# A change to a kernel

A Trainium2 kernel in raw Bass for eight cores. Each change is traced through the code before it is run; then its result is given, and at the end why.

## The inputs

The reference program's inputs, by name, type and shape, before any split over the cores:

~~~text
x: float32 [2, 1024, 256]
cond_1024: float32 [2, 256]
L0_cond_W: float32 [512, 512]
L0_cond_W_b: float32 [512]
L0_cond_U: float32 [512, 256]
L0_cond_U_b: float32 [256]
L0_attn_Wq: float32 [1024, 128]
L0_attn_Wk: float32 [256, 128]
L0_attn_Wv: float32 [256, 128]
L0_attn_Wo: float32 [256, 1024]
L0_attn_q_phase_angle: float32 [16]
L0_attn_alibi_log_slopes: float32 [16]
L0_cond2_W1: float32 [256, 256]
L0_cond2_b1: float32 [256]
L0_cond2_W2: float32 [256, 256]
L0_cond2_b2: float32 [256]
L0_ffn_Wg: float32 [8, 256]
L0_ffn_bg: float32 [8]
L0_ffn_W1: float32 [8, 64, 256]
L0_ffn_W2: float32 [8, 256, 64]
~~~

## The kernel

This version passes the check below. Parts that the changes do not touch are left out, as marked.

~~~python
from contextlib import ExitStack
import concourse.bass as bass
import numpy as np
from concourse import mybir
F32 = mybir.dt.float32
F16 = mybir.dt.float16
U32 = mybir.dt.uint32
I32 = mybir.dt.int32
ACT = mybir.ActivationFunctionType
ALU = mybir.AluOpType
AX = mybir.AxisListType
P = 128
B, T, D = 2, 1024, 256
CORES = 8
STRIPES = CORES // B
ROWS = T // STRIPES
KT = D // P
G3 = 3 * D
GT = G3 // P
WSCALE = 64.0
STEPS = 16
CHUNKS = T // STEPS
QUAD = 4
WARM = 4
AGREE = 2.0 ** -18
HEADS, GROUPS, HD = 16, 4, 64
REP = HEADS // GROUPS
INNER = HEADS * HD
IC = INNER // P
NB = T // P
KEY_CHUNKS = P // STEPS
QW = P // STRIPES
HALF_T = T // 2
SCORE_SCALE = HD ** -0.5
POS_SCALE = 16.0
PEAK_SCALE = 32.0
MASKED, MASK_STEP = -60000.0, 32.0
RING = 4
LAG = 3
ROUND = 1.5 * 2.0 ** 23
TURN = (6.28125, 0.0019340515136718750, 2 * np.pi - 6.28125 - 0.0019340515136718750)
PI_BELOW = 3.1415925
EXPERTS, RANK = 8, 64
ER = EXPERTS * RANK
MT = ER // P
QB = ROWS // P
FFN_SCALE = 2.0
TOK, POS = 0, 1
class Kept:
    pass
def build(nc, ins, out):
    with ExitStack() as ctx:
        def sb(name, shape, dt=F32):
            return ctx.enter_context(nc.sbuf_tensor(name, shape, dt))
# ... lines 55 to 82 left out
            attention_phase(nc, phase, ctx, out, kept)
def gru_phase(nc, ctx, sems, ins, kept):
    def sb(name, shape, dt=F32):
        return ctx.enter_context(nc.sbuf_tensor(name, shape, dt))
    def sem(name):
        return sems.enter_context(nc.semaphore(name))
    w_hi, w_lo = sb("w_hi", [P, 2 * KT, G3], F16), sb("w_lo", [P, 2 * KT, G3], F16)
    bias = sb("bias", [P, GT])
    scaled_bias = sb("scaled_bias", [P, GT])
    h0T = sb("h0T", [P, KT])
    xp_hi, xp_lo = sb("xp_hi", [P, GT, STEPS, CHUNKS], F16), sb("xp_lo", [P, GT, STEPS, CHUNKS], F16)
    wide = [P, KT, CHUNKS]
    starts = [sb(f"start{i}", wide) for i in range(4)]
    h32 = [sb(f"h32_{i}", wide) for i in range(2)]
    rh32, rh_hi, rh_lo = sb("rh32", wide), sb("rh_hi", wide, F16), sb("rh_lo", wide, F16)
    uh32, uh_hi, uh_lo = sb("uh32", wide), sb("uh_hi", wide, F16), sb("uh_lo", wide, F16)
    t32, t_hi, t_lo = sb("t32", wide), sb("t_hi", wide, F16), sb("t_lo", wide, F16)
    r_gate = sb("r_gate", wide)
    u_gate, u_not = [sb(f"u_gate{i}", wide) for i in range(2)], [sb(f"u_not{i}", wide) for i in range(2)]
    decay, miss, move = sb("decay", wide), sb("miss", wide), sb("move", wide)
    miss_sq = sb("miss_sq", [P, KT, CHUNKS - 1])
    worst = sb("worst", [P, 1])
    apart = sb("apart", [P, 1])
    ones = sb("ones", [P, 1])
    unsettled = sb("unsettled", [1, 1], I32)
    table_out = sb("table_out", [P, 1])
    angle, whole_turns = sb("angle", [P, HEADS]), sb("whole_turns", [P, HEADS])
    sin, half_sin, cos = sb("sin", [P, HEADS]), sb("half_sin", [P, HEADS]), sb("cos", [P, HEADS])
    slope, slope_rest = sb("slope", [P, HEADS]), sb("slope_rest", [P, HEADS])
    slope_part = sb("slope_part", [P, 3, HEADS], F16)
    wq_raw = sb("wq_raw", [P, HEADS, HD // 2, 2])
    wq_turned = sb("wq_turned", [P, HEADS, HD // 2, 2])
    even, odd = sb("even", [P, HEADS // 2, HD // 2]), sb("odd", [P, HEADS // 2, HD // 2])
    key_rows, ident_in_time, mask_q_in_time = sb("key_rows", [P, T], F16), sb("ident_in_time", [P, P], F16), sb("mask_q_in_time", [P, P], F16)
    wkv_raw = sb("wkv_raw", [P, 2, GROUPS * HD])
    c_bias = sb("c_bias", [P, 2, KT])
    c_sum, c_sig, c_h = sb("c_sum", [P, KT]), sb("c_sig", [P, KT]), sb("c_h", [P, KT])
# ... lines 120 to 123 left out
    banks = [ctx.enter_context(nc.psum_tensor(f"gru_bank{i}", [P, 512], F32)) for i in range(8)]
    r_bank, u_bank, c_bank, cand_bank, side_bank = banks[0:2], banks[2:4], banks[4:6], banks[6], banks[7]
    cand = cand_bank[:, 0:KT * CHUNKS].rearrange("p (k j) -> p k j", k=KT)
    x_in = [sem(f"x_in{c}") for c in range(2)]
# ... lines 128 to 137 left out
    start_set = sem("start_set")
    t_hi_set, t_lo_set, uh_hi_set, uh_lo_set = sem("t_hi_set"), sem("t_lo_set"), sem("uh_hi_set"), sem("uh_lo_set")
    rh_hi_set, rh_lo_set = sem("rh_hi_set"), sem("rh_lo_set")
    r_sum, u_sum, c_sum_set = sem("r_sum"), sem("u_sum"), sem("c_sum_set")
    r_set, u_set, c_set = sem("r_set"), sem("u_set"), sem("c_set")
    rh32_set, uh32_set, t32_set, h32_set = sem("rh32_set"), sem("uh32_set"), sem("t32_set"), sem("h32_set")
    decay_set = sem("decay_set")
    hist_hi_set, hist_lo_set = sem("hist_hi_set"), sem("hist_lo_set")
    moved, compared, counted = sem("moved"), sem("compared"), sem("counted")
    verdict = {name: sem(f"verdict_{name}") for name in ("pe", "act", "dve", "pool")}
    W_PARTS = (slice(0, 2 * D), slice(2 * D, G3))
    units = [(c, m) for c in range(2) for m in range(GT)]
    HALF_STEPS, HALF_CHUNKS = STEPS // 2, CHUNKS // 2
    R, U, C = 0, 1, 2
    LAYER_AT = 3
# ... lines 153 to 156 left out
    TURNED = 2
# ... lines 158 to 161 left out
    def in_blocks(state):
        return state.rearrange("p k (b j) -> p k b j", j=KEY_CHUNKS)
    def by_head(a, n):
        return a.rearrange("p (h a) -> p h a", a=1).broadcast_to((a.shape[0], a.shape[1], n))
    def sums(bank, l):
        return bank[(l // QUAD) % 2][:, :].rearrange("p (m q j) -> p m q j", m=KT, q=QUAD)[:, :, l % QUAD, :]
    def until_settled(engine, name, one_pass):
# ... lines 169 to 181 left out
    TABLES, REST, COND, LATE, KEYS = 16 * 2, 16 * 7, 16 * 2, 16 * 5, 16 * 3
# ... lines 183 to 220 left out
    def _(pool):
        G = nc.gpsimd
        done = 0
        def step(op):
            nonlocal done
            op.then_inc(prepared, 1)
            done += 1
            pool.wait_ge(prepared, done)
# ... lines 229 to 235 left out
        pool.wait_ge(bias_in, 16)
        G.tensor_scalar(scaled_bias[:, :], bias[:, :], WSCALE, None, ALU.mult).then_inc(bias_set, 1)
        step(G.memset(ones[:, :], 1.0))
        def x_high(c):
            pool.wait_ge(x_in[c], 16)
            at = slice(HALF_CHUNKS * c, HALF_CHUNKS * (c + 1))
            for k in range(KT):
                G.tensor_copy(xT_hi[:, k, :, at], xT[:, k, HALF_T * c:HALF_T * (c + 1)].rearrange("p (j l) -> p l j", l=STEPS)).then_inc(x_hi_set[c], 1)
# ... lines 244 to 248 left out
        def by_key(to, of):
            blocks = of.shape[1] // P
            step(G.tensor_copy(to.rearrange("p (b l j) -> p b l j", b=blocks, l=STEPS), of.rearrange("p (b j l) -> p b l j", b=blocks, l=STEPS)))
        def keys():
            pool.wait_ge(keys_in, KEYS)
            by_key(kept.ident_by_key[:, :], ident_in_time[:, :])
            by_key(kept.mask_q[:, :], mask_q_in_time[:, :])
            for g in range(GROUPS):
                by_key(kept.k_a[64:P, g, :], key_rows[64:P, :])
        def rotation():
            pool.wait_ge(wq_in, 16)
            for n in range(2):
                half = slice(HEADS // 2 * n, HEADS // 2 * (n + 1))
                raw, cos_w, sin_w = wq_raw[:, half, :, :], by_head(cos[:, half], HD // 2), by_head(sin[:, half], HD // 2)
                for x, first, second, op in ((0, cos_w, sin_w, ALU.subtract), (1, sin_w, cos_w, ALU.add)):
                    step(G.tensor_tensor(even[:, :, :], raw[:, :, :, 0], first, ALU.mult))
                    step(G.tensor_tensor(odd[:, :, :], raw[:, :, :, 1], second, ALU.mult))
                    step(G.tensor_tensor(wq_turned[:, half, :, x], even[:, :, :], odd[:, :, :], op))
                pool.sem_inc(rotated, 1)
# ... lines 268 to 297 left out
        def history():
            for q in range(STEPS):
                pool.wait_ge(hist_hi_set, q + 1)
                G.tensor_tensor(kept.hist_lo[:, :, :, q, :], in_blocks(h32[q % 2][:, :, :]), kept.hist_hi[:, :, :, q, :], ALU.subtract).then_inc(hist_lo_set, 1)
            pool.sem_inc(hist_hi_set, -STEPS)
# ... lines 303 to 305 left out
    def _(act):
        A = nc.scalar.activation
# ... lines 308 to 312 left out
        def weights_high(n, part):
            at = W_PARTS[part]
            act.wait_ge(w_in[n][part], 16)
            for k in range(KT * n, KT * (n + 1)):
                A(w_hi[:, k, at], w_raw[:, k, at], ACT.Copy, scale=WSCALE).then_inc(w_hi_set, 1)
        def x_high(c):
            act.wait_ge(x_in[c], 16)
            at = slice(HALF_CHUNKS * c, HALF_CHUNKS * (c + 1))
            for k in range(KT):
                A(xT_hi[:, k, :, at], xT[:, k, HALF_T * c:HALF_T * (c + 1)].rearrange("p (j l) -> p l j", l=STEPS), ACT.Copy).then_inc(x_hi_set[c], 1)
        act.wait_ge(angles_set, 1)
        A(sin[:, :], angle[:, :], ACT.Sin)
        A(half_sin[:, :], angle[:, :], ACT.Sin, scale=0.5).then_inc(sines_set, 1)
        act.wait_ge(slope_in, 16)
        A(slope[64:67, :], slope[64:67, :], ACT.Exp).then_inc(slope_exp_set, 1)
        act.wait_ge(bias_set, 1)
        A(table_out[:, :], scaled_bias[:, 0:1], ACT.Sigmoid)
        weights_high(0, 0)
        x_high(0)
# ... lines 332 to 338 left out
        def preparation():
            for j, (raw, hi, _) in enumerate(early):
                if j == 0:
                    act.wait_ge(tables_in, TABLES)
                if j >= TURNED:
                    act.wait_ge(rotated, j - TURNED + 1)
                A(hi, raw, ACT.Copy, scale=WSCALE)
                yield
                A(raw, raw, ACT.Copy, scale=WSCALE).then_inc(part_hi_set, 1)
                yield
            act.wait_ge(late_in, LATE)
            for raw, hi in late:
                A(hi, raw, ACT.Copy, scale=WSCALE)
                yield
                A(raw, raw, ACT.Copy, scale=WSCALE)
                yield
        def layer(n, to):
            if n == 0:
                act.wait_ge(small_in, 16)
            act.wait_ge(layer_sums, n + 1)
            for m in range(KT):
                if n == 0:
                    A(c_sum[:, m:m + 1], side_bank[:, m:m + 1], ACT.Identity, bias=c_bias[:, n, m:m + 1])
                last = A(to[:, m:m + 1], side_bank[:, m:m + 1], ACT.Sigmoid, bias=c_bias[:, n, m:m + 1])
            last.then_inc(layer_act, 1)
        def keep(q):
            act.wait_ge(h32_set, q + 1)
            A(kept.hist_hi[:, :, :, q, :], in_blocks(h32[q % 2][:, :, :]), ACT.Copy).then_inc(hist_hi_set, 1)
        def from_zero(l):
            act.wait_ge(u_sum, 1)
            A(u_not[0][:, :, :], sums(u_bank, l), ACT.Sigmoid, scale=-1 / WSCALE)
            act.wait_ge(c_sum_set, 1)
            A(cand, sums(c_bank, l), ACT.Tanh, scale=1 / WSCALE).then_inc(c_set, 1)
        def one_pass(first=0, beside=None, layers=None, kept_too=False):
            count, cold = STEPS - first, int(first > 0)
            if cold:
                from_zero(first)
            for q in range(cold, count):
                l = first + q
                act.wait_ge(r_sum, q + 1 - cold)
                A(r_gate[:, :, :], sums(r_bank, l), ACT.Sigmoid, scale=1 / WSCALE).then_inc(r_set, 1)
                act.wait_ge(u_sum, q + 1)
                A(u_not[q % 2][:, :, :], sums(u_bank, l), ACT.Sigmoid, scale=-1 / WSCALE)
                A(u_gate[q % 2][:, :, :], sums(u_bank, l), ACT.Sigmoid, scale=1 / WSCALE).then_inc(u_set, 1)
                act.wait_ge(c_sum_set, q + 1)
                A(cand, sums(c_bank, l), ACT.Tanh, scale=1 / WSCALE).then_inc(c_set, 1)
                if kept_too and q:
                    keep(q - 1)
                if beside is not None:
                    next(beside, None)
                if layers and q in layers:
                    layer(*layers[q])
            if kept_too:
                keep(count - 1)
            act.sem_inc(r_sum, cold - count)
            for counted_up in (u_sum, c_sum_set):
                act.sem_inc(counted_up, -count)
        work = preparation()
        one_pass(STEPS - WARM, work)
        one_pass(0, work)
        one_pass(0, work, {LAYER_AT + 5: (0, c_sig), LAYER_AT + 10: (1, kept.gate)})
        one_pass(0, work)
# ... lines 401 to 405 left out
    def _(dve):
        V = nc.vector
        def weights_low(n, part):
            at = W_PARTS[part]
            for k in range(KT * n, KT * (n + 1)):
                dve.wait_ge(w_hi_set, 2 * KT * n + KT * part + k % KT + 1)
                V.scalar_tensor_tensor(out=w_lo[:, k, at], in0=w_raw[:, k, at], scalar=WSCALE, in1=w_hi[:, k, at],
                                       op0=ALU.mult, op1=ALU.subtract).then_inc(w_split, 1)
        def x_low(c):
            for k in range(KT):
                dve.wait_ge(x_hi_set[c], k + 1)
                at = slice(HALF_CHUNKS * c, HALF_CHUNKS * (c + 1))
                V.tensor_tensor(xT_lo[:, k, :, at], xT[:, k, HALF_T * c:HALF_T * (c + 1)].rearrange("p (j l) -> p l j", l=STEPS),
                                xT_hi[:, k, :, at], ALU.subtract).then_inc(x_split, 1)
# ... lines 420 to 433 left out
            dve.wait_ge(xp_hi_set, n + 1)
            at = slice(HALF_STEPS * c, HALF_STEPS * (c + 1))
            V.scalar_tensor_tensor(out=xp_lo[:, m, at, :].rearrange("p l j -> p (l j)"), in0=banks[n % 8][:, :],
                                   scalar=scaled_bias[:, m:m + 1], in1=xp_hi[:, m, at, :].rearrange("p l j -> p (l j)"),
                                   op0=ALU.add, op1=ALU.subtract).then_inc(xp_split, 1)
        dve.wait_ge(start_set, 1)
        def warm_up():
            last = WARM - 1
            dve.wait_ge(c_set, 1)
            V.tensor_tensor(t_hi[:, :, :], cand, u_not[0][:, :, :], ALU.mult).then_inc(t_hi_set, 1)
            V.tensor_tensor(h32[0][:, :, :], cand, u_not[0][:, :, :], ALU.mult).then_inc(h32_set, 1)
            for q in range(1, WARM):
                before = h32[(q - 1) % 2][:, :, :]
                dve.wait_ge(h32_set, q)
                dve.wait_ge(r_set, q)
                V.tensor_tensor(rh_hi[:, :, :], r_gate[:, :, :], before, ALU.mult).then_inc(rh_hi_set, 1)
                dve.wait_ge(u_set, q)
                if q < last:
                    V.tensor_tensor(uh_hi[:, :, :], u_gate[q % 2][:, :, :], before, ALU.mult).then_inc(uh_hi_set, 1)
                V.tensor_tensor(uh32[:, :, :], u_gate[q % 2][:, :, :], before, ALU.mult).then_inc(uh32_set, 1)
                if q == last:
                    V.tensor_copy(t_hi[:, :, 0], h0T[:, :])
                dve.wait_ge(c_set, q + 1)
                if q < last:
                    V.tensor_tensor(t_hi[:, :, :], cand, u_not[q % 2][:, :, :], ALU.mult).then_inc(t_hi_set, 1)
                V.tensor_tensor(t32[:, :, :], cand, u_not[q % 2][:, :, :], ALU.mult).then_inc(t32_set, 1)
                dve.wait_ge(uh32_set, q)
                dve.wait_ge(t32_set, q)
                if q < last:
                    V.tensor_tensor(h32[q % 2][:, :, :], t32[:, :, :], uh32[:, :, :], ALU.add).then_inc(h32_set, 1)
            V.tensor_tensor(t_hi[:, :, 1:CHUNKS], t32[:, :, 0:CHUNKS - 1], uh32[:, :, 0:CHUNKS - 1], ALU.add).then_inc(t_hi_set, 1)
            V.tensor_tensor(starts[0][:, :, 1:CHUNKS], t32[:, :, 0:CHUNKS - 1], uh32[:, :, 0:CHUNKS - 1], ALU.add).then_inc(start_set, 1)
            dve.sem_inc(c_set, -WARM)
            for counted_up in (r_set, u_set, uh32_set, t32_set, h32_set):
                dve.sem_inc(counted_up, 1 - WARM)
            dve.wait_ge(start_set, 2)
        def steps(start, precise, with_decay=True, kept_too=False):
            last = STEPS - 1
            for q in range(STEPS):
                before = h32[(q - 1) % 2][:, :, :] if q else start[:, :, :]
                if q:
                    dve.wait_ge(h32_set, q)
                dve.wait_ge(r_set, q + 1)
                V.tensor_tensor(rh_hi[:, :, :], r_gate[:, :, :], before, ALU.mult).then_inc(rh_hi_set, 1)
                if precise:
                    V.tensor_tensor(rh32[:, :, :], r_gate[:, :, :], before, ALU.mult).then_inc(rh32_set, 1)
                    dve.wait_ge(rh32_set, q + 1)
                    V.tensor_tensor(rh_lo[:, :, :], rh32[:, :, :], rh_hi[:, :, :], ALU.subtract).then_inc(rh_lo_set, 1)
                dve.wait_ge(u_set, q + 1)
                if q < last:
                    V.tensor_tensor(uh_hi[:, :, :], u_gate[q % 2][:, :, :], before, ALU.mult).then_inc(uh_hi_set, 1)
                V.tensor_tensor(uh32[:, :, :], u_gate[q % 2][:, :, :], before, ALU.mult).then_inc(uh32_set, 1)
                if precise and q < last:
                    dve.wait_ge(uh32_set, q + 1)
                    V.tensor_tensor(uh_lo[:, :, :], uh32[:, :, :], uh_hi[:, :, :], ALU.subtract).then_inc(uh_lo_set, 1)
                if with_decay and q:
                    if q > 1:
                        dve.wait_ge(decay_set, q - 1)
                    V.tensor_tensor(decay[:, :, :], decay[:, :, :] if q > 1 else u_gate[0][:, :, :], u_gate[q % 2][:, :, :], ALU.mult).then_inc(decay_set, 1)
                dve.wait_ge(c_set, q + 1)
                not_u = u_not[q % 2][:, :, :]
                if q < last:
                    V.tensor_tensor(t_hi[:, :, :], cand, not_u, ALU.mult).then_inc(t_hi_set, 1)
                V.tensor_tensor(t32[:, :, :], cand, not_u, ALU.mult).then_inc(t32_set, 1)
                dve.wait_ge(uh32_set, q + 1)
                dve.wait_ge(t32_set, q + 1)
                if precise and q < last:
                    V.tensor_tensor(t_lo[:, :, :], t32[:, :, :], t_hi[:, :, :], ALU.subtract).then_inc(t_lo_set, 1)
                if kept_too and q >= 2:
                    dve.wait_ge(hist_lo_set, q - 1)
                V.tensor_tensor(h32[q % 2][:, :, :], t32[:, :, :], uh32[:, :, :], ALU.add).then_inc(h32_set, 1)
            dve.wait_ge(h32_set, STEPS)
        def take_off(precise):
            for counted_up in (r_set, u_set, c_set, h32_set, uh32_set, t32_set):
                dve.sem_inc(counted_up, -STEPS)
            if precise:
                dve.sem_inc(rh32_set, -STEPS)
        ends = h32[(STEPS - 1) % 2]
        moves = 0
        def correct(was, now, precise):
            nonlocal moves
            V.tensor_tensor(miss[:, :, 0:CHUNKS - 1], ends[:, :, 0:CHUNKS - 1], was[:, :, 1:CHUNKS], ALU.subtract).then_inc(moved, 1)
            dve.wait_ge(decay_set, STEPS - 1)
            dve.wait_ge(moved, moves + 1)
            for k in range(KT):
                V.tensor_tensor_scan(move[:, k, 1:CHUNKS], decay[:, k, 0:CHUNKS - 1], miss[:, k, 0:CHUNKS - 1], 0.0, ALU.mult, ALU.add).then_inc(moved, 1)
            dve.wait_ge(moved, moves + 1 + KT)
            V.tensor_tensor(t_hi[:, :, :], was[:, :, :], move[:, :, :], ALU.add).then_inc(t_hi_set, 1)
            V.tensor_tensor(now[:, :, :], was[:, :, :], move[:, :, :], ALU.add).then_inc(moved, 1)
            moves += 2 + KT
            dve.wait_ge(moved, moves)
            if precise:
                V.tensor_tensor(t_lo[:, :, :], now[:, :, :], t_hi[:, :, :], ALU.subtract).then_inc(t_lo_set, 1)
            dve.sem_inc(decay_set, 1 - STEPS)
        def compare():
            V.tensor_tensor(miss[:, :, 0:CHUNKS - 1], ends[:, :, 0:CHUNKS - 1], starts[-1][:, :, 1:CHUNKS], ALU.subtract).then_inc(compared, 1)
            dve.wait_ge(compared, 1)
            V.tensor_tensor(miss_sq[:, :, :], miss[:, :, 0:CHUNKS - 1], miss[:, :, 0:CHUNKS - 1], ALU.mult).then_inc(compared, 1)
            dve.wait_ge(compared, 2)
            V.tensor_reduce(worst[:, :], miss_sq[:, :, :].rearrange("p k j -> p (k j)"), AX.X, ALU.max).then_inc(compared, 1)
            dve.wait_ge(compared, 3)
            V.tensor_scalar(apart[:, :], worst[:, :], AGREE ** 2, None, ALU.is_gt).then_inc(counted, 1)
            dve.sem_inc(compared, -3)
        def conclude():
            dve.wait_ge(hist_lo_set, STEPS)
            dve.sem_inc(hist_lo_set, -STEPS)
            take_off(True)
            dve.wait_ge(verdict["dve"], 1)
            dve.sem_inc(verdict["dve"], -1)
            V.tensor_copy(unsettled[:, :], side_bank[0:1, 0:1]).then_inc(verdict["dve"], 1)
            dve.wait_ge(verdict["dve"], 1)
            for name in ("pe", "act", "pool"):
                dve.sem_inc(verdict[name], 1)
        def last_pass():
            steps(starts[-1], True, with_decay=False, kept_too=True)
            compare()
            conclude()
        def again():
            V.tensor_copy(starts[-1][:, :, 1:CHUNKS], ends[:, :, 0:CHUNKS - 1]).then_inc(compared, 1)
            dve.wait_ge(compared, 1)
            V.tensor_copy(t_hi[:, :, :], starts[-1][:, :, :]).then_inc(compared, 1)
            dve.wait_ge(compared, 2)
            dve.sem_inc(compared, -2)
            V.tensor_tensor(t_lo[:, :, :], starts[-1][:, :, :], t_hi[:, :, :], ALU.subtract).then_inc(t_lo_set, 1)
            dve.sem_inc(t_hi_set, 1)
            last_pass()
        warm_up()
        for i, (precise, next_precise) in enumerate(((False, False), (False, True), (True, True))):
            steps(starts[i], precise)
            take_off(precise)
            correct(starts[i], starts[i + 1], next_precise)
        last_pass()
        until_settled(dve, "dve", again)
    @block.tensor
    def _(pe):
        MM = nc.tensor.matmul
        def keep_warm(count):
            for _ in range(count):
                MM(banks[0][0:HD, 0:GROUPS * HD], kept.v_hi[:, 0, 0, HD:2 * HD], kept.v_hi[:, 0, :, HD:2 * HD], start=True, stop=True)
        pe.wait_ge(warm_set, 1)
        pe.wait_ge(x_in[0], 16)
        keep_warm(24)
        for n, (c, m) in enumerate(units):
            if n >= 8:
                pe.wait_ge(xp_split, n - 7)
            cols, at = slice(P * m, P * (m + 1)), slice(HALF_STEPS * c, HALF_STEPS * (c + 1))
            for half in x_hi_set:
                pe.wait_ge(half, KT)
            for i, (w, x) in enumerate(((w_hi, xT_hi), (w_lo, xT_hi), (w_hi, xT_lo))):
                for k in range(KT):
                    pe.wait_ge(w_split if i == 1 else w_hi_set, KT * (m >= 2 * KT) + k + 1)
                    if i == 2:
                        pe.wait_ge(x_split, 2 * KT)
                    mm = MM(banks[n % 8][:, :], w[:, k, cols], x[:, k, at, :].rearrange("p l j -> p (l j)"), start=(k == 0 and i == 0), stop=(k == KT - 1 and i == 2))
            mm.then_inc(xp_sums, 1)
        pe.wait_ge(w_hi_set, 4 * KT)
        pe.wait_ge(w_split, 4 * KT)
        pe.wait_ge(ident_in, 32)
        pe.wait_ge(xp_split, len(units))
        def input_parts(quad, inputs):
            for g, bank in enumerate((r_bank, u_bank, c_bank)):
                for m in range(KT):
                    for i, xp in enumerate(inputs):
                        yield MM(bank[quad % 2][:, 256 * m:256 * (m + 1)], kept.ident16[:, :], xp[:, KT * g + m, QUAD * quad:QUAD * (quad + 1), :],
                                 start=(m == 0 and i == 0), stop=True, skip_group_check=True)
        def products(bank, l, g, of, weights):
            dst = sums(bank, l)
            for k in range(KT):
                for w in weights:
                    for m in range(KT):
                        mm = MM(dst[:, m, :], w[:, KT + k, g * D + m * P:g * D + (m + 1) * P], of[:, k, :],
                                start=False, stop=True, skip_group_check=True)
            return mm
        def take(work, count):
            for _, _mm in zip(range(count), work):
                pass
        def one_pass(precise, inputs=(xp_hi, xp_lo), first=0, beside=iter(())):
            both = (w_hi, w_lo) if precise else (w_hi,)
            count, cold = STEPS - first, int(first > 0)
            share = -(-KT * GT // 2 * len(inputs) // QUAD)
            for n, mm in enumerate(input_parts(first // QUAD, inputs)):
                if cold and n == 2 * KT * len(inputs) - 1:
                    mm.then_inc(u_sum, 1)
            if cold:
                mm.then_inc(c_sum_set, 1)
            ahead = iter(())
            for q in range(cold, count):
                l = first + q
                if l % QUAD == 0:
                    ahead = input_parts(l // QUAD + 1, inputs) if l + QUAD < STEPS else iter(())
                if q > cold:
                    pe.wait_ge(uh_hi_set, q - cold)
                    products(r_bank, l, R, uh_hi, both)
                    products(u_bank, l, U, uh_hi, both)
                    if precise:
                        pe.wait_ge(uh_lo_set, q)
                        products(r_bank, l, R, uh_lo, (w_hi,))
                        products(u_bank, l, U, uh_lo, (w_hi,))
                pe.wait_ge(t_hi_set, q + 1 - cold)
                mm = products(r_bank, l, R, t_hi, both)
# ... lines 634 to 636 left out
                mm.then_inc(r_sum, 1)
                mm = products(u_bank, l, U, t_hi, both)
                if precise:
                    mm = products(u_bank, l, U, t_lo, (w_hi,))
                mm.then_inc(u_sum, 1)
                take(ahead, share // 2)
# ... lines 643 to 651 left out
            pe.sem_inc(rh_hi_set, cold - count)
            pe.sem_inc(uh_hi_set, 1 + cold - count)
            if precise:
                for counted_up in (t_lo_set, rh_lo_set):
                    pe.sem_inc(counted_up, -count)
                pe.sem_inc(uh_lo_set, 1 - count)
        def layers():
            for _ in range(LAYER_AT):
                yield
            for n, (w, rhs) in enumerate(((c1T, h0T), (c2T, c_h))):
                if n == 0:
                    pe.wait_ge(cond_in, COND)
                    pe.wait_ge(h0_in, 16)
                else:
                    yield
                    pe.wait_ge(layer_h, 1)
                for m in range(KT):
                    for k in range(KT):
                        mm = MM(side_bank[:, m:m + 1], w[:, k, P * m:P * (m + 1)], rhs[:, k:k + 1],
                                start=(m == 0 and k == 0), stop=True, skip_group_check=True)
                        if m == k == KT - 1:
                            mm.then_inc(layer_sums, 1)
                        yield
        def check():
            pe.wait_ge(counted, 1)
            pe.sem_inc(counted, -1)
            MM(side_bank[0:1, 0:1], apart[:, :], ones[:, :], start=True, stop=True).then_inc(verdict["dve"], 1)
        def last_pass():
            one_pass(True)
            check()
# ... lines 682 to 685 left out
        one_pass(True)
        keep_warm(8)
        check()
        keep_warm(8)
        until_settled(pe, "pe", last_pass)
def attention_phase(nc, ctx, sems, out, kept):
    def sb(name, shape, dt=F32):
        return ctx.enter_context(nc.sbuf_tensor(name, shape, dt))
    def sem(name):
        return sems.enter_context(nc.semaphore(f"att_{name}"))
# ... lines 696 to 717 left out
    LOW_ROW = 32
# ... lines 719 to 723 left out
    banks = [ctx.enter_context(nc.psum_tensor(f"att_bank{i}", [P, 512], F32)) for i in range(8)]
# ... lines 725 to 727 left out
    def by_tile(bank, tiles):
        return bank[:, 0:P * tiles].rearrange("p (m q) -> p m q", m=tiles)
    mine_sums, mine_set = sem("mine_sums"), sem("mine_set")
    late_split = sem("late_split")
    LATE_PARTS = 1 + IC + 2 * KT + MT
# ... lines 733 to 744 left out
    HALF_NB = NB // 2
    tiles = [(g, half, kb) for g in range(GROUPS) for half in range(2) for kb in range(HALF_NB * (half + 1))]
    PER_GROUP = len(tiles) // GROUPS
    sides = [("k", 0, 0), ("q", 0, 0), ("k", 0, 1), ("v", 0, 0), ("v", 1, 0), ("q", 1, 0), ("v", 2, 0), ("v", 3, 0),
             ("k", 1, 0), ("k", 1, 1), ("q", 2, 0), ("q", 3, 0)]
    AHEAD = 4
    SIDE_AT = {0: 4, 2: 5, 4: 6, 5: 7, 7: 8, 8: 9, 10: 10, PER_GROUP + 8: 11}
    SIDE_AT_TILE = {j: t for t, j in SIDE_AT.items()}
    SIDE_BANK = [4, 5, 6, 7, 5, 6, 7, 6, 7, 6, 7, 4]
    PARTS = {"k": 2, "q": 2, "v": 1}
    parts_before = [sum(PARTS[kind] for kind, _, _ in sides[:j]) for j in range(len(sides) + 1)]
    copies_before = [sum(kind != "v" for kind, _, _ in sides[:j]) for j in range(len(sides) + 1)]
    def bank_before(j):
        return max((i for i in range(j) if SIDE_BANK[i] == SIDE_BANK[j]), default=None)
    def needs(g, half):
        return max([sides.index(("k", g // 2, c)) for c in range(half + 1)] + [sides.index(("q", g, 0))])
    maxima = [(g, qb, c) for g in range(GROUPS) for qb in range(NB) for c in range(qb // HALF_NB + 1)]
    PER_MAX = 3 * HALF_NB
# ... lines 763 to 769 left out
    for g in range(1, GROUPS):
        beside[PER_GROUP * (g - 1) + (9 if g == 1 else 8)].append(("row", 2 * g))
        beside[PER_GROUP * g + 2].append(("row", 2 * g + 1))
    turns = before_tiles + [op for ops in beside for op in ops]
    HALF_USED = [HALF_NB, PER_GROUP]
    def max_width(i):
        _, qb, c = maxima[i]
        return min(HALF_T, P * (qb + 1 - HALF_NB * c))
    def first_block(t):
        _, half, kb = tiles[t]
        return max(0, kb - HALF_NB * half)
    def tile_view(buffer, t):
        return buffer[:, 0:P * (HALF_NB - first_block(t))]
    def head_view(bank):
        return bank.rearrange("p (b h i) -> p h b i", b=HALF_NB, h=REP)
    def block_view(columns):
        return columns.rearrange("p (b i) -> p b i", i=QW)
    FIRST_PACK, SECOND_PACK, FIRST_HIGH, SECOND_HIGH, FIRST_LOW, SECOND_LOW = 6, 2, 1, 8, 2, 9
    block = ctx.enter_context(nc.Block())
    @block.sync
    def _(sp):
        for q in range(QB):
            sp.wait_ge(out_set, q + 1)
            sp.dma_start(out.rearrange("(m p) t -> p m t", p=P)[:, :, P * q:P * (q + 1)], outT[:, :, P * q:P * (q + 1)]).then_inc(stored, 16)
        sp.wait_ge(stored, 16 * QB)
    @block.gpsimd
    def _(pool):
        G = nc.gpsimd
        def outputs_low(g, half):
            at = slice(P * half, P * (half + 1))
            pool.wait_ge(att_hi_set, 2 * g + half + 1)
            G.tensor_tensor(att_lo[:, 2 * g:2 * g + 2, at], att[:, 2 * g:2 * g + 2, at], att_hi[:, 2 * g:2 * g + 2, at], ALU.subtract
                            ).then_inc(att_split, 1)
        def low_parts():
            parts = [(kept.wg_raw, kept.wg_hi, kept.wg_lo, slice(0, KT), slice(0, EXPERTS))]
            parts += [(kept.wo_raw, kept.woT_hi, kept.woT_lo, slice(c, c + 1), slice(0, D)) for c in range(IC)]
            parts += [(kept.w1_raw, kept.w1_hi, kept.w1_lo, slice(k, k + 1), slice(256 * n, 256 * (n + 1))) for k in range(KT) for n in range(2)]
            parts += [(kept.w2_raw, kept.w2T_hi, kept.w2T_lo, slice(m, m + 1), slice(0, D)) for m in range(MT)]
            for raw, hi, lo, row, at in parts:
                yield G.tensor_tensor(lo[:, row, at], raw[:, row, at], hi[:, row, at], ALU.subtract).then_inc(late_split, 1)
        LATE_FROM = 8
        late = low_parts()
        for t in range(len(tiles)):
# ... lines 813 to 816 left out
            G.tensor_tensor(tile_view(probs_lo[r], t), tile_view(probs[r], t), tile_view(probs_hi[r], t), ALU.subtract
                            ).then_inc(probs_split, 1)
            if g and n in (FIRST_LOW, SECOND_LOW):
                outputs_low(g - 1, (FIRST_LOW, SECOND_LOW).index(n))
            elif t >= LATE_FROM:
# ... lines 822 to 825 left out
    def _(act):
        A = nc.scalar.activation
        A(table_out[:, :], ident[:, 0:1], ACT.Exp)
        def side_high(j):
# ... lines 830 to 832 left out
            if kind == "v":
                A(v_hi[:, 2 * n:2 * n + 2, :, 0:HD], bank[:, :].rearrange("p (a g d) -> p a g d", a=2, g=GROUPS), ACT.Copy,
                  scale=1 / WSCALE).then_inc(side_hi, 1)
            else:
                for e in range(2):
                    rows = bank[HD * e:HD * (e + 1), :]
                    if kind == "k":
                        A(k_a[0:HD, 2 * n + e, HALF_T * c:HALF_T * (c + 1)], rows, ACT.Copy, scale=1 / WSCALE).then_inc(side_hi, 1)
                    else:
                        A(q_a[0:HD, n, :, e:REP:2, :], rows.rearrange("p (b a i) -> p b a i", a=2, b=NB), ACT.Copy,
                          scale=1 / WSCALE).then_inc(side_hi, 1)
        def row(i):
            g, half = divmod(i, 2)
            act.wait_ge(row_turned, i + 1)
            A(q_a[96:97, g, HALF_NB * half:HALF_NB * (half + 1), :, :].rearrange("p b h i -> p (b h i)"),
              m_bank[turns.index(("row", i)) % 2][0:1, :], ACT.Copy).then_inc(row_set, 1)
        def pack(g, half):
            act.wait_ge(probs_used, PER_GROUP * g + HALF_USED[half])
            if g:
                act.wait_ge(share_set, 2 * (2 * (g - 1) + half + 1))
            for b in range(2):
                A(prob_sums[half][HD * b:HD * (b + 1), :, :].rearrange("p e (c i) -> p e c i", i=QW),
                  head_view(o_bank[g % 2][half][HD:P, :])[:, 2 * b:2 * b + 2, :, :], ACT.Copy).then_inc(sums_packed, 1)
        def outputs_high(g, half):
            at = slice(P * half, P * (half + 1))
            act.wait_ge(att_set, 4 * (2 * g + half + 1))
            A(att_hi[:, 2 * g:2 * g + 2, at], att[:, 2 * g:2 * g + 2, at], ACT.Copy).then_inc(att_hi_set, 1)
# ... lines 860 to 862 left out
        for t in range(len(tiles)):
# ... lines 864 to 867 left out
            tile = tile_view(s_bank[t % 2], t)
            A(tile_view(probs[r], t), tile, ACT.Exp, scale=SCORE_SCALE)
            A(tile_view(probs_hi[r], t), tile, ACT.Exp, scale=SCORE_SCALE).then_inc(probs_set, 1)
            if t in SIDE_AT:
                side_high(SIDE_AT[t])
            if g and n == SECOND_PACK:
                pack(g - 1, 1)
            if g and n in (FIRST_HIGH, SECOND_HIGH):
                outputs_high(g - 1, (FIRST_HIGH, SECOND_HIGH).index(n))
            if n == FIRST_PACK:
# ... lines 878 to 885 left out
        def hidden_of(q):
            act.wait_ge(h_sums, q + 1)
            A(hidden[:, q, :, :], by_tile(h_bank[q], MT), ACT.Gelu, scale=1 / WSCALE).then_inc(h_set, 1)
        for q in range(QB):
            at = slice(P * q, P * (q + 1))
# ... lines 891 to 893 left out
        act.wait_ge(margin_set, 1)
        A(tanh[:, :], margin[:, :], ACT.Tanh, scale=0.5).then_inc(tanh_set, 1)
        hidden_of(1)
        act.wait_ge(weight_turned, 1)
# ... lines 898 to 902 left out
    def _(dve):
        V = nc.vector
# ... lines 905 to 908 left out
        def side_low(j):
# ... lines 910 to 912 left out
            for e in range(PARTS[kind]):
# ... lines 914 to 916 left out
                elif kind == "k":
                    to, of, high = k_b[0:HD, 2 * n + e, at], bank[HD * e:HD * (e + 1), :], k_a[0:HD, 2 * n + e, at]
                else:
                    to, of, high = (q_b[HD:P, n, :, e:REP:2, :],
                                    bank[HD * e:HD * (e + 1), :].rearrange("p (b a i) -> p b a i", a=2, b=NB),
                                    q_a[0:HD, n, :, e:REP:2, :])
                V.scalar_tensor_tensor(out=to, in0=of, scalar=1 / WSCALE, in1=high, op0=ALU.mult, op1=ALU.subtract).then_inc(side_lo, 1)
            if kind == "k":
                V.tensor_copy(k_b[HD:P, 2 * n:2 * n + 2, at], k_a[0:HD, 2 * n:2 * n + 2, at]).then_inc(side_copied, 1)
            elif kind == "q":
                V.tensor_copy(q_b[0:HD, n, :, :, :], q_a[0:HD, n, :, :, :]).then_inc(side_copied, 1)
        def maximum(i):
            g, qb, c = maxima[i]
            dve.wait_ge(peak_sums, i + 1)
            V.tensor_reduce(peak[:, c, g, qb:qb + 1], m_bank[turns.index(("max", i)) % 2][:, 0:max_width(i)], AX.X, ALU.max).then_inc(peak_done, 1)
        def peaks(i):
            g, half = divmod(i, 2)
            blocks = slice(HALF_NB * half, HALF_NB * (half + 1))
            dve.wait_ge(peak_done, max_before[i + 1])
            if half:
                V.tensor_tensor(peak_late[:, g, :], peak[:, 0, g, blocks], peak[:, 1, g, blocks], ALU.max).then_inc(peak_joined, 1)
                dve.wait_ge(peak_joined, g + 1)
            V.tensor_scalar(peak16[:, g, blocks], peak_late[:, g, :] if half else peak[:, 0, g, blocks], -1 / PEAK_SCALE, None, ALU.mult
                            ).then_inc(peak_set, 1)
        def take(ops):
            for op, i in ops:
                if op == "max":
                    maximum(i)
                    if i + 1 in max_before:
                        peaks(max_before.index(i + 1) - 1)
# ... lines 947 to 972 left out
        def outputs_low(half):
            c, at = 2 * GROUPS - 2, slice(P * half, P * (half + 1))
            dve.wait_ge(att_hi_set, c + half + 1)
            V.tensor_tensor(att_lo[:, c:c + 2, at], att[:, c:c + 2, at], att_hi[:, c:c + 2, at], ALU.subtract).then_inc(last_split, 1)
        def residual(q):
            at = slice(P * q, P * (q + 1))
            dve.wait_ge(y_sums, q + 1)
            V.scalar_tensor_tensor(out=x1T[:, :, at], in0=by_tile(y_bank[q], KT), scalar=1 / WSCALE, in1=kept.x_rows[:, :, at],
                                   op0=ALU.mult, op1=ALU.add).then_inc(x1_set, 1)
            dve.wait_ge(x1_set, q + 1)
            for m in range(KT):
                V.tensor_scalar(fT[:, m, at], x1T[:, m, at], kept.gate[:, m:m + 1], None, ALU.mult).then_inc(f_set, 1)
        def gated_low(q):
            at = slice(P * q, P * (q + 1))
            dve.wait_ge(f_hi_set, q + 1)
            V.tensor_tensor(f_lo[:, :, at], fT[:, :, at], f_hi[:, :, at], ALU.subtract).then_inc(f_split, 1)
# ... lines 989 to 996 left out
        V.scalar_tensor_tensor(out=logits[:, :, :], in0=l_bank[:, 0:QB * EXPERTS].rearrange("p (q e) -> p q e", q=QB), scalar=1 / WSCALE,
                               in1=kept.bg_wide[:, :].rearrange("p (a e) -> p a e", a=1).broadcast_to((P, QB, EXPERTS)),
                               op0=ALU.mult, op1=ALU.add).then_inc(router, 1)
# ... lines 1000 to 1041 left out
    def _(pe):
# ... lines 1043 to 1068 left out
        def bank_of(turn_no):
            if turn_no >= 2:
                kind, i = turns[turn_no - 2]
                pe.wait_ge(*((peak_done, i + 1) if kind == "max" else (row_set, i + 1)))
            return m_bank[turn_no % 2]
        def maximum(i):
            g, qb, c = maxima[i]
            if i % PER_MAX in (0, HALF_NB):
                pe.wait_ge(side_hi, parts_before[needs(g, qb // HALF_NB) + 1])
            dst, width = bank_of(turns.index(("max", i))), max_width(i)
            masked = c == qb // HALF_NB
            mm = MM(dst[:, 0:width], q_a[0:67, g, qb, :, :].rearrange("p h i -> p (h i)"), k_a[0:67, g, HALF_T * c:HALF_T * c + width],
                    start=True, stop=True, skip_group_check=True)
            if masked:
                mm = MM(dst[:, width - P:width], big_ident[:, :], kept.mask_q[:, :], start=False, stop=True, skip_group_check=True)
            mm.then_inc(peak_sums, 1)
        def row(i):
            g, half = divmod(i, 2)
            pe.wait_ge(peak_set, i + 1)
            dst = bank_of(turns.index(("row", i)))
            for b in range(HALF_NB):
                qb = HALF_NB * half + b
                mm = MM(dst[0:1, P * b:P * (b + 1)], peak16[:, g, qb:qb + 1], ident16[:, :],
                        start=b == 0, stop=True, skip_group_check=True)
            mm.then_inc(row_turned, 1)
# ... lines 1094 to 1110 left out
        def use(t):
# ... lines 1112 to 1117 left out
            if kb == 0 and g:
                pe.wait_ge(side_lo, parts_before[max(j for j, i in enumerate(SIDE_BANK) if i == 4 + 2 * (g % 2) + half and SIDE_AT_TILE.get(j, 0) <= t) + 1])
            pe.wait_ge(probs_split, t + 1)
            dst = o_bank[g % 2][half][:, P * first_block(t):]
# ... lines 1122 to 1124 left out
        def outputs(g, q):
            at = slice(P * q, P * (q + 1))
            pe.wait_ge(*((att_split, 2 * g + q + 1) if g < GROUPS - 1 else (last_split, q + 1)))
            for m in range(KT):
                for c in (2 * g, 2 * g + 1):
                    for i, (w, a) in enumerate(((kept.woT_hi, att_hi), (kept.woT_lo, att_hi), (kept.woT_hi, att_lo))):
                        mm = MM(by_tile(y_bank[q], KT)[:, m, :], w[:, c, P * m:P * (m + 1)], a[:, c, at],
                                start=(g == 0 and m == 0 and c == 0 and i == 0), stop=True, skip_group_check=True)
            if g == GROUPS - 1:
                mm.then_inc(y_sums, 1)
# ... lines 1135 to 1149 left out
        def take(ops):
            for op, i in ops:
                (maximum if op == "max" else row)(i)
        def keep_warm(count, bank=s_bank[1]):
            for _ in range(count):
                MM(bank[0:HD, 0:GROUPS * HD], v_hi[:, 0, 0, HD:2 * HD], v_hi[:, 0, :, HD:2 * HD], start=True, stop=True)
# ... lines 1156 to 1211 left out
_INS = {"xT": (D, T), "xT_rows": (D, ROWS), "cond": (P, KT), "W": (2 * D, 2 * D), "U": (2 * D, D), "gru_bias": (P, GT),
# ... lines 1213 to 1217 left out
def build_program(nc):
    ins = {name: nc.dram_tensor(f"in_{name}", shape, F32, kind="ExternalInput").ap() for name, shape in _INS.items()}
    ins |= {name: nc.dram_tensor(f"in_{name}", shape, F16, kind="ExternalInput").ap() for name, shape in _INS16.items()}
    out = nc.dram_tensor("outT", (D, ROWS), F32, kind="ExternalOutput").ap()
    build(nc, ins, out)
def constants():
    key_rows = np.zeros((P - HD, T), np.float16)
    key_rows[0:3] = POS_SCALE * np.arange(T)
    key_rows[32] = PEAK_SCALE
    spread = np.zeros((64, ER), np.float16)
    for row in (0, 32):
        spread[row:row + EXPERTS] = np.repeat(np.eye(EXPERTS), RANK, axis=1)
    return {"ident": np.eye(P, dtype=np.float32), "ident16": np.eye(P, dtype=np.float16),
            "big_ident": (MASK_STEP * np.eye(P)).astype(np.float16), "key_rows": key_rows, "spread": spread,
            "expert_no": np.arange(EXPERTS, dtype=np.float32).reshape(1, EXPERTS)}
def stripe_constants(s):
    queries, keys = STRIPES * np.arange(QW) + s, np.arange(P)
    mask = np.where(keys[None, :] > queries[:, None], MASKED, 0.0).astype(np.float16)
    return {"mask_q": np.tile(mask, (REP, 1)), "mask_k": np.ascontiguousarray(mask.T),
            "stripe_is": (np.arange(STRIPES) == s).astype(np.float32).reshape(1, STRIPES)}
# ... lines 1238 to 1255 left out
    for core in range(CORES):
# ... lines 1257 to 1261 left out
    for core in range(CORES):
# ... lines 1263 to 1266 left out
~~~

## The check

Each version is built for the chip and then run in the instruction-level simulator with its race detector on. The run must end, and the outputs must be finite and agree with the reference within bounds. A version can fail by a data race, a semaphore race, a deadlock, NaN or inf, wrong values, a read of memory that it has not written, or a refusal by the build. The simulator fills memory that was never written with NaN and refuses most reads of bytes that still belong to an earlier tile.

## Change 1, to the kernel above

~~~diff
--- before.py
+++ after.py
@@ -98,7 +98,7 @@
     uh32, uh_hi, uh_lo = sb("uh32", wide), sb("uh_hi", wide, F16), sb("uh_lo", wide, F16)
     t32, t_hi, t_lo = sb("t32", wide), sb("t_hi", wide, F16), sb("t_lo", wide, F16)
     r_gate = sb("r_gate", wide)
-    u_gate, u_not = [sb(f"u_gate{i}", wide) for i in range(2)], [sb(f"u_not{i}", wide) for i in range(2)]
+    u_gate, u_not = [sb(f"u_gate{i}", wide) for i in range(3)], [sb(f"u_not{i}", wide) for i in range(2)]
     decay, miss, move = sb("decay", wide), sb("miss", wide), sb("move", wide)
     miss_sq = sb("miss_sq", [P, KT, CHUNKS - 1])
     worst = sb("worst", [P, 1])
@@ -379,7 +379,7 @@
                 A(r_gate[:, :, :], sums(r_bank, l), ACT.Sigmoid, scale=1 / WSCALE).then_inc(r_set, 1)
                 act.wait_ge(u_sum, q + 1)
                 A(u_not[q % 2][:, :, :], sums(u_bank, l), ACT.Sigmoid, scale=-1 / WSCALE)
-                A(u_gate[q % 2][:, :, :], sums(u_bank, l), ACT.Sigmoid, scale=1 / WSCALE).then_inc(u_set, 1)
+                A(u_gate[q % 3][:, :, :], sums(u_bank, l), ACT.Sigmoid, scale=1 / WSCALE).then_inc(u_set, 1)
                 act.wait_ge(c_sum_set, q + 1)
                 A(cand, sums(c_bank, l), ACT.Tanh, scale=1 / WSCALE).then_inc(c_set, 1)
                 if kept_too and q:
@@ -449,8 +449,8 @@
                 V.tensor_tensor(rh_hi[:, :, :], r_gate[:, :, :], before, ALU.mult).then_inc(rh_hi_set, 1)
                 dve.wait_ge(u_set, q)
                 if q < last:
-                    V.tensor_tensor(uh_hi[:, :, :], u_gate[q % 2][:, :, :], before, ALU.mult).then_inc(uh_hi_set, 1)
-                V.tensor_tensor(uh32[:, :, :], u_gate[q % 2][:, :, :], before, ALU.mult).then_inc(uh32_set, 1)
+                    V.tensor_tensor(uh_hi[:, :, :], u_gate[q % 3][:, :, :], before, ALU.mult).then_inc(uh_hi_set, 1)
+                V.tensor_tensor(uh32[:, :, :], u_gate[q % 3][:, :, :], before, ALU.mult).then_inc(uh32_set, 1)
                 if q == last:
                     V.tensor_copy(t_hi[:, :, 0], h0T[:, :])
                 dve.wait_ge(c_set, q + 1)
@@ -481,15 +481,11 @@
                     V.tensor_tensor(rh_lo[:, :, :], rh32[:, :, :], rh_hi[:, :, :], ALU.subtract).then_inc(rh_lo_set, 1)
                 dve.wait_ge(u_set, q + 1)
                 if q < last:
-                    V.tensor_tensor(uh_hi[:, :, :], u_gate[q % 2][:, :, :], before, ALU.mult).then_inc(uh_hi_set, 1)
-                V.tensor_tensor(uh32[:, :, :], u_gate[q % 2][:, :, :], before, ALU.mult).then_inc(uh32_set, 1)
+                    V.tensor_tensor(uh_hi[:, :, :], u_gate[q % 3][:, :, :], before, ALU.mult).then_inc(uh_hi_set, 1)
+                V.tensor_tensor(uh32[:, :, :], u_gate[q % 3][:, :, :], before, ALU.mult).then_inc(uh32_set, 1)
                 if precise and q < last:
                     dve.wait_ge(uh32_set, q + 1)
                     V.tensor_tensor(uh_lo[:, :, :], uh32[:, :, :], uh_hi[:, :, :], ALU.subtract).then_inc(uh_lo_set, 1)
-                if with_decay and q:
-                    if q > 1:
-                        dve.wait_ge(decay_set, q - 1)
-                    V.tensor_tensor(decay[:, :, :], decay[:, :, :] if q > 1 else u_gate[0][:, :, :], u_gate[q % 2][:, :, :], ALU.mult).then_inc(decay_set, 1)
                 dve.wait_ge(c_set, q + 1)
                 not_u = u_not[q % 2][:, :, :]
                 if q < last:
@@ -502,6 +498,10 @@
                 if kept_too and q >= 2:
                     dve.wait_ge(hist_lo_set, q - 1)
                 V.tensor_tensor(h32[q % 2][:, :, :], t32[:, :, :], uh32[:, :, :], ALU.add).then_inc(h32_set, 1)
+                if with_decay and q:
+                    if q > 1:
+                        dve.wait_ge(decay_set, q - 1)
+                    V.tensor_tensor(decay[:, :, :], decay[:, :, :] if q > 1 else u_gate[0][:, :, :], u_gate[q % 3][:, :, :], ALU.mult).then_inc(decay_set, 1)
             dve.wait_ge(h32_set, STEPS)
         def take_off(precise):
             for counted_up in (r_set, u_set, c_set, h32_set, uh32_set, t32_set):
@@ -572,7 +572,7 @@
                 MM(banks[0][0:HD, 0:GROUPS * HD], kept.v_hi[:, 0, 0, HD:2 * HD], kept.v_hi[:, 0, :, HD:2 * HD], start=True, stop=True)
         pe.wait_ge(warm_set, 1)
         pe.wait_ge(x_in[0], 16)
-        keep_warm(24)
+        keep_warm(36)
         for n, (c, m) in enumerate(units):
             if n >= 8:
                 pe.wait_ge(xp_split, n - 7)
~~~

### Trace

1. The diff, hunk by hunk.
 - Allocation: `u_gate` grows from two SBUF tiles to three, each `[P, KT, CHUNKS]` F32. `u_not` stays at two.
 - ACT `one_pass`: the write goes to `u_gate[q % 3]`.
 - DVE `warm_up`: the two reads, for `uh_hi` and `uh32`, use `u_gate[q % 3]`.
 - DVE `steps`: the same two reads use `q % 3`. The decay block, with its `decay_set` wait, leaves its place before `dve.wait_ge(c_set, q + 1)`.
 - DVE `steps`: the block reappears after the write of `h32[q % 2]`, reading `u_gate[0]` and `u_gate[q % 3]`.
 - PE: `keep_warm(24)` becomes `keep_warm(36)`, on `banks[0]`.

2. Allocation. One tile is 2 * 64 * 4 = 512 bytes per partition, so growth is 512 bytes; the whole total cannot be formed from the printed lines. The name `u_gate2` clashes with no printed name. All three tiles start at partition 0, so a decay with two SBUF inputs keeps both in one quadrant, which avoids the different-quadrant hang.

3. Do writer and readers name the same tile on every trip?
 - Warm pass: `one_pass(STEPS - WARM, work)` has first = 12, count = 4, cold = 1, so ACT writes at q = 1, 2, 3: tiles 1, 2, 0. `warm_up` reads at q = 1, 2, 3: tiles 1, 2, 0, each after `dve.wait_ge(u_set, q)`. Of the gate tiles, `from_zero` writes only `u_not[0]`, and DVE at q = 0 reads only that.
 - Full pass: ACT writes tiles 0, 1, 2, 0 at q = 0 to 3, tile 1 at q = 7 and tile 0 at q = 15. `steps` reads the same index after `dve.wait_ge(u_set, q + 1)`.
 - Tile 2 is first written at warm q = 2, before its first read there. Every byte read has been written under that name.

4. Are the decay values unchanged? At q = 1 the product is `u_gate[0]` times `u_gate[1]`: steps 0 and 1. At q = 2 it is `decay` times tile 2, at q = 3 `decay` times tile 0 (holding step 3), and at q = 15 `decay` times tile 0 (step 15). The literal `u_gate[0]` is used only at q = 1, where tile 0 should still hold step 0. Values agree, provided no tile is overwritten early; the next two steps test that.

5. Can ACT overwrite a tile that the late decay(q) still reads? The order of events:
 - DVE step q issues `t_hi` with `.then_inc(t_hi_set, 1)` before decay(q). PE step q + 1 may then run, give `u_sum`, and let ACT write tile (q + 1) % 3. For decay(q) with q > 1 that is a different tile from q % 3. For decay(1), which reads tiles 0 and 1, ACT writes tile 2. With two tiles it would have been tile 0, so the third is needed.
 - ACT step q + 2 needs PE step q + 2, which waits `t_hi_set` for the `t_hi` of DVE step q + 1. It writes tile (q + 2) % 3, again different for q > 1.
 - ACT step q + 3 returns to tile q % 3. It needs the `t_hi` of DVE step q + 2, issued after decay(q + 1), which passed `dve.wait_ge(decay_set, q)`. That value means decay(q) has completed. For q = 2: decay(3) waits for 2, then `t_hi` of step 4 is issued, then ACT step 5 writes tile 2. Closed by semaphore.

6. The special case is tile 0 in decay(1). It is overwritten at ACT step 3, released by `t_hi` of DVE step 2. The first wait naming decay(1) is in decay(2), after that `t_hi`. Does anything order the read of tile 0 before the overwrite? Decay(1) is issued at the end of step 1; behind it on DVE come `rh_hi`, `uh_hi`, `uh32` and `t_hi` of step 2. The Trainium skill's VectorE page describes the datapath as a FIFO stream whose next op is normally held by the drain, and warns that this is not a visibility fence for a read after a write. Here the hazard is the reverse: an earlier read against a later write by another engine.
 Another chain is also present: `rh_hi` of step 2 increments `rh_hi_set`, and ACT writes tile 0 only after several later DVE operations have completed. Completion of a later element-streaming op on an in-order queue implies that decay(1) had consumed its inputs. In the old code the gap was shorter: decay(1) directly preceded `t_hi` of step 1, which released ACT step 2 onto tile 0, with no wait on decay(1). The new code leaves four DVE operations between. The order rests on in-order VectorE execution and the `t_hi_set` signal behind decay(1), not on a wait for `decay_set`.

7. Pass boundaries. Decay(15) reads tile 0, and the next pass's ACT step 0 writes tile 0. That write needs `t_hi` from `correct`, issued after `dve.wait_ge(decay_set, STEPS - 1)`, value 15, all fifteen decays done. After `warm_up`, tile 0 was last read by `uh32` at q = 3, completed at `dve.wait_ge(uh32_set, q)` before the final `t_hi` is issued.

8. `decay_set` values. Increments come only at q = 1 to 15. Waits are for 1 to 14 inside the loop, then 15 in `correct`, which subtracts 15 only after that wait. `take_off` does not touch it. The in-place `decay` is read after its previous write has been waited for. The next pass's decay(1) overwrites `decay` after the scans, completed under the `moved` waits. No wait can be met by a foreign increment, and none depends on something issued behind it.

9. The removed position. Did the old `decay_set` wait before `t_hi` protect anything else?
 - `t32` and `uh32` have their own waits before `h32` is formed; `t_lo` waits on `t32`; `uh_lo` waits on `uh32_set`.
 - `t_hi` is overwritten only after `c_set` of the step, which follows the PE products that read it.
 - `last_pass` calls `steps` with `with_decay=False` and `warm_up` has no decay, so both instruction orders already stand without that wait.
 - The neighbours at the new place are `h32` before and `rh_hi` of the next step after; decay touches neither's output, and `rh_hi` still waits `h32_set`.

10. `keep_warm(36)`. Twelve further matmuls write `banks[0]` with `start=True`, from the same `kept.v_hi` operands after `warm_set`. Unit n = 0 then writes the same bank on the same engine with `start=True`; matmuls complete in program order by the Trainium skill's TensorE page. No other engine reads `banks[0]` before `xp_sums`. No semaphore count depends on 24.

11. Lines 634-636 and 643-651 of PE `one_pass` are left out, as is part of `until_settled`; the printed lines carry the chain used here. The riskiest access is decay(1)'s late read of `u_gate[0]` against ACT's write at step 3, closed by the third tile and by `t_hi` of step 2 being queued behind it on VectorE; later decays are closed by `dve.wait_ge(decay_set, q - 1)`. No fault was found, and the version is expected to pass.

Verdict before the run: it passes the check (chance of passing: 94 in 100).

### Result

The version passed the check. It also gave the right result on a Trainium2 chip.

## Why change 1 passed

A near version failed with a data race:

~~~text
RaceCondition: Single-core race (core 0)
WRITE(u_gate0) without proper synchronization with prior op READ(u_gate0) which is DVE instruction #61, but this WRITE is only synchronized with DVE instructions through #58.
Prior Instruction I-1261 : DVE TensorTensor out=[dt.float32@decay_set:[[128, 128], [1, 128]]] in=[dt.float32@u_gate0_set:[[128, 128], [1, 128]], dt.float32@u_gate1_set:[[128, 128], [1, 128]]] op=AluOpType.mult  update:S[decay_set]++1
Current Instruction I-444 : ACT Activation out=[dt.float32@u_gate0_set:[[128, 128], [1, 128]]] in=[dt.float32@gru_bank2_set+128:[[512, 128], [256, 2], [1, 64]], 0, 0.015625, 0] func=ActivationFunctionType.Sigmoid  update:S[u_set]++1
~~~

From that version to this one (the hunks that bear on the fault; 2 others are left out):

~~~diff
--- before.py
+++ after.py
@@ -99,5 +99,5 @@
     t32, t_hi, t_lo = sb("t32", wide), sb("t_hi", wide, F16), sb("t_lo", wide, F16)
     r_gate = sb("r_gate", wide)
-    u_gate, u_not = [sb(f"u_gate{i}", wide) for i in range(2)], [sb(f"u_not{i}", wide) for i in range(2)]
+    u_gate, u_not = [sb(f"u_gate{i}", wide) for i in range(3)], [sb(f"u_not{i}", wide) for i in range(2)]
     decay, miss, move = sb("decay", wide), sb("miss", wide), sb("move", wide)
     miss_sq = sb("miss_sq", [P, KT, CHUNKS - 1])
@@ -380,5 +380,5 @@
                 act.wait_ge(u_sum, q + 1)
                 A(u_not[q % 2][:, :, :], sums(u_bank, l), ACT.Sigmoid, scale=-1 / WSCALE)
-                A(u_gate[q % 2][:, :, :], sums(u_bank, l), ACT.Sigmoid, scale=1 / WSCALE).then_inc(u_set, 1)
+                A(u_gate[q % 3][:, :, :], sums(u_bank, l), ACT.Sigmoid, scale=1 / WSCALE).then_inc(u_set, 1)
                 act.wait_ge(c_sum_set, q + 1)
                 A(cand, sums(c_bank, l), ACT.Tanh, scale=1 / WSCALE).then_inc(c_set, 1)
@@ -502,5 +502,5 @@
                     if q > 1:
                         dve.wait_ge(decay_set, q - 1)
-                    V.tensor_tensor(decay[:, :, :], decay[:, :, :] if q > 1 else u_gate[0][:, :, :], u_gate[q % 2][:, :, :], ALU.mult).then_inc(decay_set, 1)
+                    V.tensor_tensor(decay[:, :, :], decay[:, :, :] if q > 1 else u_gate[0][:, :, :], u_gate[q % 3][:, :, :], ALU.mult).then_inc(decay_set, 1)
             dve.wait_ge(h32_set, STEPS)
         def take_off(precise):
~~~

The easiest place to break is decay(1), moved behind `t_hi`, `t32` and `h32` of step 1. It reads `u_gate[0]` and tile 1. In the near version ACT step 2 rewrites tile 0. In a pass that is not precise, that write needs `u_sum`, which needs the r and u products of PE step 2, which need nothing from DVE later than the `t_hi` of step 1.

The message fits. I-444 reads `gru_bank2_set+128` with scale 0.015625: the positive sigmoid for slot 2 of a quad in `u_bank[0]`, so step 2 or 10. I-1261 reads both gate tiles and writes `decay`, which only q = 1 does, so the write that follows it is that of step 2. In a pass that is not precise, `t_hi`, `t32`, `h32` and decay are consecutive, so #58 is likely `t_hi` and #61 is decay(1).

With `range(3)` and `q % 3`, ACT step 2 writes tile 2. Tile 0 is rewritten at step 3, released by the `t_hi` of DVE step 2, queued behind decay(1). The deciding rule is that a signal from one VectorE compute instruction covers the compute instructions before it. The message's "through #58" shows it, and the Trainium skill calls that queue strict FIFO. In the passing kernel decay(1) stood before `t_hi` of step 1, so the same rule protected it with two tiles. For q > 1, `dve.wait_ge(decay_set, q - 1)` adds a completed wait. The near version on a chip: not run.

The trace in hindsight. The forecast was right. Steps 5 and 6 decided it: they find that two tiles would let ACT step 2 hit tile 0, and that the third tile moves the overwrite to step 3, behind decay(1).

Step 6 is false in "The new code leaves four DVE operations between". Between decay(1) and `t_hi` of step 2 stand three (`rh_hi`, `uh_hi`, `uh32`) in a pass that is not precise, and six in a precise one. Step 6 also credits the FIFO to the VectorE page; that page describes the drain, and the strict FIFO queue is stated on the PSUM and TensorE pages.

Step 6 left the order resting on in-order VectorE execution. The message's "through #58" and the pass show that the detector accepts it; the right result on a chip is one run's evidence. Step 11 notes left-out lines of PE `one_pass`; the printed `t_hi_set` wait carries the argument.

To carry over. When a read is moved behind the instruction whose signal lets another engine rewrite its buffer, find the next signal on a compute instruction queued after the read. Check that the buffer count delays the rewrite until that signal, including a special first trip that reads two of the buffers.
